# A change to a kernel

A Trainium2 kernel in Tile for eight cores. Each change is traced through the code before it is run; then its result is given, and at the end why.

## The inputs

From the reference program:

~~~python
kernel_name = 'mk_flamingo_gated_d1_seqx_r4_f8da83'
~~~

The reference program's inputs, by name, type and shape, before any split over the cores:

~~~text
x: bfloat16 [64, 128, 256]
ctx_1024: bfloat16 [64, 128, 256]
g_xattn: bfloat16 [1]
g_ffn: bfloat16 [1]
L0_ffn_w_router: bfloat16 [256, 16]
L0_ffn_b_router: bfloat16 [16]
L0_ffn_w1: bfloat16 [1024, 256]
L0_ffn_b1: bfloat16 [1024]
L0_ffn_w2: bfloat16 [256, 1024]
L0_ffn_b2: bfloat16 [256]
~~~

## The kernel

This version passes the check below.

~~~python
import numpy as np
from concourse import bass, mybir
from concourse.libnrt import get_dma_mask_from_physical, logical_to_physical_core_id, PhysicalAddress
BF = mybir.dt.bfloat16
F32 = mybir.dt.float32
ALU = mybir.AluOpType
AF = mybir.ActivationFunctionType
ENG = mybir.EngineType
NB, S, D, H, NH, NE = 8, 128, 256, 1024, 16, 16
NC = 8
BIG = -1.0e30
def input_shard_spec():
    sh = (("core_a", "core_b", "hbm"), None, None)
    return {"x": sh, "ctx_1024": sh}
def _consts(nc):
    import ml_dtypes
    ident = np.eye(128, dtype=np.float32)
    p = np.arange(128)
    par = np.stack([(p // 16) % 2 == 0, (p // 16) % 2 == 1], axis=1).astype(np.float32)
    ind = np.zeros((16, H), np.float32)
    for e in range(NE):
        ind[e, 64 * e:64 * (e + 1)] = 1.0
    return (
        nc.inline_tensor(ident.astype(ml_dtypes.bfloat16), "ident_c"),
        nc.inline_tensor(par, "par_c"),
        nc.inline_tensor(ind.astype(ml_dtypes.bfloat16), "ind_c"),
    )
def kernel(tc, ins, outs):
    nc = tc.nc
    out = outs[0]
    x_d, c_d = ins["x"], ins["ctx_1024"]
    ident_d, par_d, ind_d = _consts(nc)
    with (
        tc.sbuf_pool(name="const", bufs=1) as cp,
        tc.sbuf_pool(name="work", bufs=3) as wp,
        tc.sbuf_pool(name="pt", bufs=3) as ptp,
        tc.psum_pool(name="ps", bufs=2) as sp,
        tc.psum_pool(name="pm", bufs=1) as mp,
    ):
        ident = cp.tile([128, 128], BF, name="ident")
        par = cp.tile([128, 2], F32, name="par")
        ind = cp.tile([128, H], BF, name="ind")
        mks = [cp.tile([128, 128], BF, name=f"mk{i}") for i in range(3)]
        xt = [cp.tile([128, 2, D], BF, name=f"x{i}") for i in range(4)]
        vt = [cp.tile([128, 2, D + 16], BF, name=f"v{i}") for i in range(4)]
        w1n = cp.tile([128, 8, D], BF, name="w1n")
        w2n = cp.tile([128, 2, H], BF, name="w2n")
        wr = cp.tile([128, 2, NE], BF, name="wr")
        br = cp.tile([128, NE], BF, name="br")
        b2 = cp.tile([128, D], BF, name="b2")
        g = cp.tile([128, 2], BF, name="g")
        xv = x_d[:, :, :].rearrange("b s d -> s b d")
        cv = c_d[:, :, :].rearrange("b s d -> s b d")
        w1v = ins["L0_ffn_w1"][:, :].rearrange("(c p) d -> p c d", p=128)
        nc.scalar.dma_start(out=w1n[:, 0:4, :], in_=w1v[:, 0:4, :])
        nc.scalar.preload_act_table_set("natural_log_exp_and_others")
        nc.sync.dma_start(out=xt[0][:, 0, :], in_=xv[:, 0, :])
        nc.sync.dma_start(out=ident[:], in_=ident_d[:, :])
        nc.sync.dma_start(out=vt[0][:, 0, 0:D], in_=cv[:, 0, :])
        nc.sync.dma_start(out=xt[0][:, 1, :], in_=xv[:, 1, :])
        nc.sync.dma_start(out=par[:], in_=par_d[:, :])
        nc.sync.dma_start(out=w1n[:, 4:8, :], in_=w1v[:, 4:8, :])
        nc.sync.dma_start(out=vt[0][:, 1, 0:D], in_=cv[:, 1, :])
        nc.sync.dma_start(out=xt[1][:], in_=xv[:, 2:4, :])
        nc.sync.dma_start(out=w2n[:], in_=ins["L0_ffn_w2"][:, :].rearrange("(c p) h -> p c h", p=128))
        nc.gpsimd.memset(ind[:], 0.0)
        for i in range(4):
            nc.gpsimd.memset(vt[i][:, :, D:D + 16], 1.0)
        nc.gpsimd.dma_start(out=g[:, 0:1], in_=ins["g_xattn"][:].unsqueeze(0).to_broadcast([128, 1]))
        nc.gpsimd.dma_start(out=g[:, 1:2], in_=ins["g_ffn"][:].unsqueeze(0).to_broadcast([128, 1]))
        nc.gpsimd.dma_start(out=wr[:], in_=ins["L0_ffn_w_router"][:, :].rearrange("(c p) e -> p c e", p=128))
        nc.gpsimd.dma_start(out=b2[:], in_=ins["L0_ffn_b2"][:].unsqueeze(0).to_broadcast([128, D]))
        nc.sync.dma_start(out=vt[1][:, :, 0:D], in_=cv[:, 2:4, :])
        nc.sync.dma_start(out=xt[2][:], in_=xv[:, 4:6, :])
        nc.sync.dma_start(out=ind[1:17, :], in_=ind_d[:, :])
        nc.sync.dma_start(out=ind[0:1, :], in_=ins["L0_ffn_b1"][:].unsqueeze(0))
        nc.sync.dma_start(out=br[:], in_=ins["L0_ffn_b_router"][:].unsqueeze(0).to_broadcast([128, NE]))
        nc.sync.dma_start(out=vt[2][:, :, 0:D], in_=cv[:, 4:6, :])
        nc.sync.dma_start(out=xt[3][:], in_=xv[:, 6:8, :])
        nc.sync.dma_start(out=vt[3][:, :, 0:D], in_=cv[:, 6:8, :])
        tg = cp.tile([128, 2], F32, name="tg")
        eps = cp.tile([128, 1], F32, name="eps")
        ones = cp.tile([128, 128], BF, name="ones")
        wrf = cp.tile([128, 2, NE], F32, name="wrf")
        wrh = cp.tile([128, 2, 2, NE], BF, name="wrh")
        w1T = cp.tile([128, 2, H], BF, name="w1T")
        w2T = cp.tile([128, 8, D], BF, name="w2T")
        recv = cp.tile([128, NC, NB, D], BF, name="recv")
        yo = [cp.tile([128, D], BF, name=f"yo{b}") for b in range(NB)]
        mv1 = [cp.tile([128, 2, 2], F32, name=f"mv1_{i}") for i in range(4)]
        nm1 = [cp.tile([128, 2], F32, name=f"nm1_{i}") for i in range(4)]
        rs1 = [cp.tile([128, 2], F32, name=f"rs1_{i}") for i in range(4)]
        xh = [cp.tile([128, D], BF, name=f"xh{b}") for b in range(NB)]
        bank = {"o": "a", "tx": "a", "lp": "a", "mT": "c", "hp0": "b", "tq": "b", "hp1": "c", "y": "d"}
        def mtile(name, tag=None):
            return mp.tile([128, 512], F32, name=name, tag=tag or bank[name])
        def mtile_bf(name, tag=None):
            return mp.tile([128, 1024], BF, name=name, tag=tag or bank[name])
        def X(b):
            return xt[b // 2][:, b % 2, :]
        def V(b):
            return vt[b // 2][:, b % 2, :]
        st = {}
        def ln1_stats_v(i, js=(0, 1)):
            for j in js:
                s6 = wp.tile([128, 6], F32, name="s6")
                nc.vector.bn_stats(s6[:], xt[i][:, j, :])
                nc.vector.bn_aggr(mv1[i][:, j, :], s6[:])
            w = slice(js[0], js[-1] + 1)
            nc.vector.tensor_scalar(nm1[i][:, w], mv1[i][:, w, 0], -1.0, None, ALU.mult)
        def ln1_stats_a(i, js=(0, 1)):
            w = slice(js[0], js[-1] + 1)
            nc.scalar.activation(rs1[i][:, w], mv1[i][:, w, 1], AF.Ln, bias=eps[:])
            nc.scalar.activation(rs1[i][:, w], rs1[i][:, w], AF.Exp, scale=-0.5)
        def ln1_stats(i, js=(0, 1)):
            ln1_stats_v(i, js)
            ln1_stats_a(i, js)
        def mvn(v):
            if ("mvn", v) not in st:
                st["mvn", v] = wp.tile([128, 2, 2], F32, name="mvn")
            return st["mvn", v]
        def ln1_next(b):
            s6 = wp.tile([128, 6], F32, name="s6")
            nc.vector.bn_stats(s6[:], X(b))
            yield
            mv = mvn(b - 4)
            nc.vector.bn_aggr(mv[:, 1, :], s6[:])
            yield
            nm = wp.tile([128, 1], F32, name="nmn")
            nc.vector.tensor_scalar(nm[:], mv[:, 1, 0:1], -1.0, None, ALU.mult)
            st["nm", b] = nm
            yield
        def ln1_apply(b, eng):
            i, j = b // 2, b % 2
            if b >= 4:
                eng.tensor_scalar(xh[b][:], X(b), st.pop(("nm", b))[:], st.pop(("rs", b))[:], ALU.add, ALU.mult)
                return
            eng.tensor_scalar(xh[b][:], X(b), nm1[i][:, j:j + 1], rs1[i][:, j:j + 1], ALU.add, ALU.mult)
        def T_pe(b):
            p = mtile_bf("tq")
            for c in range(2):
                nc.tensor.transpose(p[:, 128 * c:128 * c + 128], xh[b][:, 128 * c:128 * c + 128], ident[:])
            for c in range(2):
                nc.tensor.transpose(p[:, 256 + 128 * c:384 + 128 * c], V(b)[:, 128 * c:128 * c + 128], ident[:])
            st["tq", b] = p
        def T_ev(b):
            p = st.pop(("tq", b))
            kT = wp.tile([128, 2, 128], BF, name="kT")
            qT = wp.tile([128, 2, 2, 128], BF, name="qT")
            pq = p[:, 0:256].rearrange("p (c q) -> p c q", c=2)
            nc.vector.tensor_scalar(qT[:, :, 0, :], pq, par[:, 0:1], None, ALU.mult)
            yield
            nc.vector.tensor_scalar(qT[:, :, 1, :], pq, par[:, 1:2], None, ALU.mult)
            yield
            nc.vector.tensor_copy(kT[:], p[:, 256:512].rearrange("p (c q) -> p c q", c=2))
            st["qk", b] = (qT, kT)
            yield
        def S_pe(b):
            qT, kT = st.pop(("qk", b))
            ss = [sp.tile([128, 8, 128], F32, name="s") for _ in range(2)]
            for c in range(2):
                for t in range(2):
                    for g2 in range(2):
                        r = 32 * (2 * t + g2)
                        nc.tensor.matmul(
                            ss[t][:, 4 * g2 + 2 * c:4 * g2 + 2 * c + 2, :],
                            lhsT=kT[r:r + 32, c, :], rhs=qT[r:r + 32, c, :, :],
                            start=True, stop=True, tile_position=(r, 0))
            for t in range(2):
                st["s", b, t] = ss[t]
        def S_exp(b, t):
            P = ptp.tile([128, 8, 128], BF, name=f"P{t}")
            nc.scalar.activation(P[:], st.pop(("s", b, t))[:], AF.Exp, scale=0.25)
            st["P", b, t] = P
        def S_mask(b, t):
            P = st["P", b, t]
            nc.gpsimd.affine_select(out=P[:], in_=P[:], pattern=[[0, 8], [1, 128]], compare_op=ALU.is_ge,
                                    fill=0.0, base=0, channel_multiplier=-1)
        def PV_pe(b, t):
            if t == 0:
                st["o", b] = mtile("o")
            o = st["o", b]
            P = st.pop(("P", b, t))
            for i in range(8):
                g2, c, eo = (i >> 2) & 1, (i >> 1) & 1, i & 1
                h = 8 * c + 2 * (2 * t + g2) + eo
                rhs = V(b)[:, 16 * h:D + 16].rearrange("p (n d) -> p n d", d=16)[:, ::(16 - h), :]
                nc.tensor.matmul(o[:, 32 * h:32 * h + 32], lhsT=P[:, i, :], rhs=rhs, start=True, stop=True)
        def PV_ev(b):
            o = st.pop(("o", b))
            ov = o[:].rearrange("p (h n d) -> p h n d", h=16, n=2)
            a = wp.tile([128, D], BF, name="a")
            rd = wp.tile([128, 16, 1], F32, name="rd")
            nc.vector.reciprocal(rd[:], ov[:, :, 1, 0:1])
            yield
            nc.vector.scalar_tensor_tensor(a[:].rearrange("p (h d) -> p h d", h=16), ov[:, :, 0, :], tg[:, 0:1],
                                           rd[:].to_broadcast([128, 16, 16]), ALU.mult, ALU.mult)
            yield
            x1 = wp.tile([128, D], BF, name="x1")
            nc.vector.tensor_tensor(x1[:], a[:], X(b), ALU.add)
            st["x1", b] = [x1]
            yield
            s6 = wp.tile([128, 6], F32, name="s6f")
            mv = mvn(b)
            nc.vector.bn_stats(s6[:], x1[:])
            yield
            nc.vector.bn_aggr(mv[:, 0, :], s6[:])
            st["x1", b] += [mv]
            yield
            x1b = wp.tile([128, D], BF, name="x1b")
            nc.vector.tensor_tensor(x1b[:], x1[:], b2[:], ALU.add)
            st["x1b", b] = x1b
            yield
        def PV_rs(b):
            mv = st["x1", b][1]
            n = 2 if b + 4 < NB else 1
            lnv = wp.tile([128, 2], F32, name="lnv")
            rr = wp.tile([128, 2], F32, name="rr")
            r2g = wp.tile([128, 1], F32, name="r2g")
            mk = mks[b % 3]
            nc.scalar.activation(lnv[:, 0:n], mv[:, 0:n, 1], AF.Ln, bias=eps[:])
            nc.scalar.activation(rr[:, 0:n], lnv[:, 0:n], AF.Exp, scale=-0.5)
            r2 = rr[:, 0:1]
            if n == 2:
                st["rs", b + 4] = rr[:, 1:2]
            st["x1", b] += [r2, mk, r2g]
            yield
            nc.scalar.activation(mk[:, 0:1], lnv[:, 0:1], AF.Exp, scale=0.5)
            nc.scalar.activation(mk[:, 32:33], mv[:, 0, 0:1], AF.Copy)
            nc.scalar.activation(r2g[:], rr[:, 0:1], AF.Copy, scale=tg[:, 1:2])
            yield
        def X_pe(b):
            x1 = st["x1", b][0]
            p = mtile_bf("tx")
            for c in range(2):
                nc.tensor.transpose(p[:, 128 * c:128 * c + 128], x1[:, 128 * c:128 * c + 128], ident[:])
            st["tx", b] = p
        def X_ev(b):
            xT = wp.tile([128, 2, 128], BF, name="xT")
            nc.vector.tensor_copy(xT[:], st.pop(("tx", b))[:, 0:256].rearrange("p (c q) -> p c q", c=2))
            st["xT", b] = xT
        def R_pe(b):
            xT = st["xT", b]
            lp = mtile("lp")
            for c in range(2):
                for l in range(2):
                    nc.tensor.matmul(lp[:, 0:16], lhsT=xT[:, c, :], rhs=wrh[:, l, c, :], start=(c + l == 0),
                                     stop=(c + l == 2))
            st["lp", b] = lp
        def R_ev(b):
            _, _, r2, mk, _ = st["x1", b]
            lg = wp.tile([128, 16], F32, name="lg")
            nc.vector.scalar_tensor_tensor(lg[:], st.pop(("lp", b))[:, 0:16], r2, br[:], ALU.mult, ALU.add)
            yield
            m8 = wp.tile([128, 8], F32, name="m8")
            nc.vector.max(m8[:], lg[:])
            yield
            nc.vector.tensor_scalar(mk[:, 1:17], lg[:], m8[:, 3:4], BIG, ALU.is_lt, ALU.mult)
            yield
        def M_pe(b):
            p = mtile_bf("mT")
            nc.tensor.transpose(p[:, 0:128], st["x1", b][3][:], ident[:])
            st["mT", b] = p
        def M_ev(b):
            mT = wp.tile([128, 128], BF, name="mTs")
            nc.vector.tensor_copy(mT[:], st.pop(("mT", b))[:, 0:128])
            st["mTs", b] = mT
        def F1_pe(b, half, jjs=(0, 1, 2, 3)):
            xT, mT = st["xT", b], st["mTs", b]
            if jjs[0] == 0:
                st["hp", b, half] = mtile(f"hp{half}")
            hp = st["hp", b, half]
            for jj in jjs:
                j = 4 * half + jj
                for c in range(2):
                    nc.tensor.matmul(hp[:, 128 * jj:128 * jj + 128], lhsT=w1T[:, c, 128 * j:128 * j + 128],
                                     rhs=xT[:, c, :], start=(c == 0), stop=False)
                nc.tensor.matmul(hp[:, 128 * jj:128 * jj + 128], lhsT=ind[:, 128 * j:128 * j + 128], rhs=mT[:],
                                 start=False, stop=True)
        def F1_ev(b, half):
            hT = wp.tile([128, 4, 128], BF, name=f"hT{half}")
            nc.scalar.activation(hT[:], st.pop(("hp", b, half))[:].rearrange("p (j q) -> p j q", j=4), AF.Relu)
            st["hT", b, half] = hT
        def F2_pe(b, half):
            if half == 0:
                st["y", b] = mtile("y")
            hT = st.pop(("hT", b, half))
            for jj in range(4):
                j = 4 * half + jj
                nc.tensor.matmul(st["y", b][:, 0:256], lhsT=hT[:, jj, :], rhs=w2T[:, j, :], start=(j == 0), stop=(j == 7))
        def F2_ev(b):
            _, _, _, _, r2g = st.pop(("x1", b))
            nc.vector.scalar_tensor_tensor(yo[b][:], st.pop(("y", b))[:, 0:256], r2g[:], st.pop(("x1b", b))[:], ALU.mult, ALU.add)
        def W1(k):
            p = mtile_bf("tw", "cd"[k])
            for c in range(2):
                for j in range(4):
                    nc.tensor.transpose(p[:, 512 * c + 128 * j:512 * c + 128 * j + 128],
                                        w1n[:, 4 * k + j, 128 * c:128 * c + 128], ident[:])
            yield
            nc.vector.tensor_copy(w1T[:, :, 512 * k:512 * k + 512], p[:].rearrange("p (c h) -> p c h", c=2))
            yield
        def W2(j2):
            p = mtile_bf("tw", "c")
            for jj in range(4):
                j = 4 * j2 + jj
                for c in range(2):
                    nc.tensor.transpose(p[:, 256 * jj + 128 * c:256 * jj + 128 * c + 128],
                                        w2n[:, c, 128 * j:128 * j + 128], ident[:])
            yield
            dst, src = w2T[:, 4 * j2:4 * j2 + 4, :], p[:].rearrange("p (j d) -> p j d", j=4)
            nc.scalar.copy(dst, src)
            yield
        def WS(k):
            p = mtile("ws", "d")
            for c in range(2):
                nc.tensor.matmul(p[:], lhsT=ones[:], rhs=w1T[:, c, 512 * k:512 * k + 512], start=(c == 0),
                                 stop=(c == 1))
            yield
            nc.scalar.activation(ind[32:33, 512 * k:512 * k + 512], p[32:33, :], AF.Copy, scale=-256.0)
            yield
        def WR():
            p = mtile("wc", "d")
            for c in range(2):
                nc.tensor.matmul(p[:, 0:16], lhsT=ones[:], rhs=wr[:, c, :], start=(c == 0), stop=(c == 1))
            yield
            for c in range(2):
                nc.vector.tensor_tensor(wrf[:, c, :], wr[:, c, :], p[:, 0:16], ALU.subtract)
            nc.vector.tensor_copy(wrh[:, 0, :, :], wrf[:])
            nc.vector.tensor_tensor(wrh[:, 1, :, :], wrf[:], wrh[:, 0, :, :], ALU.subtract)
            yield
        def gates():
            nc.vector.tensor_scalar(tg[:], tg[:], 1.0, None, ALU.add)
            nc.vector.reciprocal(tg[:], tg[:])
            nc.vector.tensor_scalar(tg[:], tg[:], -2.0, 1.0, ALU.mult, ALU.add)
        ovw = out[:, :, :].rearrange("(r b) s d -> s r b d", r=NC)
        phys = [logical_to_physical_core_id(n) for n in range(128)]
        def send(b):
            for arm in tc.SwitchCoreId([ENG.Pool, ENG.SP], n=128):
                r = arm.logical % 8
                root = phys[arm.logical - r]
                if r:
                    pa = PhysicalAddress.from_phys(root)
                    cc.remote_dma(recv[:, r, b, :], yo[b][:], remote_sem=cc.sems[b], pid=pa.pnc,
                                  routing_id=pa.rid, dma_engine_mask=get_dma_mask_from_physical(int(arm), root))
                else:
                    if b == 0:
                        cc.wait_entry_barrier(synchronizes=[])
                    nc.sync.dma_start(out=ovw[:, 0, b, :], in_=yo[b][:])
                    inc = sum(bin(get_dma_mask_from_physical(phys[arm.logical + q], root)).count("1")
                              for q in range(1, 8))
                    cc.wait_inc(cc.sems[b], inc, acquire=[recv[:, 1:8, b, :]])
                    nc.sync.dma_start(out=ovw[:, 1:8, b, :], in_=recv[:, 1:8, b, :])
        with tc.collective(replica_groups=[list(range(8))], shared_outs=[recv[:]], sems=NB) as cc:
            with tc.manual_schedule(engines={ENG.PE, ENG.Activation, ENG.DVE, ENG.Pool}):
                nc.vector.memset(eps[:], 1e-5)
                for m in mks:
                    nc.gpsimd.memset(m[:], 0.0)
                nc.vector.memset(ones[:], 1.0 / 256)
                def go(g, n=9):
                    for _ in range(n):
                        if next(g, 1):
                            break
                w10, w11, w20, w21, ws0, ws1, wc = W1(0), W1(1), W2(0), W2(1), WS(0), WS(1), WR()
                w10, w11, w20, w21, ws0, ws1, wc = W1(0), W1(1), W2(0), W2(1), WS(0), WS(1), WR()
                ln1_stats(0, (0,))
                ln1_apply(0, nc.vector)
                ln1_stats(0, (1,))
                T_pe(0)
                go(w10, 1)
                go(T_ev(0))
                ln1_apply(1, nc.vector)
                go(w10, 1)
                S_pe(0)
                S_exp(0, 0)
                S_mask(0, 0)
                nc.scalar.activation(tg[:], g[:], AF.Exp, scale=2.0)
                S_exp(0, 1)
                S_mask(0, 1)
                T_pe(1)
                go(w11, 1)
                go(T_ev(1))
                gates()
                go(w11, 1)
                S_pe(1)
                S_exp(1, 0)
                ln1_stats(1)
                ln1_apply(2, nc.gpsimd)
                S_mask(1, 0)
                S_exp(1, 1)
                ln1_apply(3, nc.gpsimd)
                S_mask(1, 1)
                go(ws0)
                PV_pe(0, 0)
                PV_pe(0, 1)
                go(wc, 1)
                go(w20)
                T_pe(2)
                pv = PV_ev(0)
                te = T_ev(2)
                ln = ln1_next(4)
                go(pv, 1)
                go(ln, 1)
                go(pv, 1)
                go(ln, 1)
                go(pv, 1)
                go(ln, 1)
                go(wc, 1)
                X_pe(0)
                go(pv, 1)
                X_ev(0)
                go(pv, 1)
                go(te)
                go(ws1)
                go(w21)
                S_pe(2)
                rs = PV_rs(0)
                go(rs, 1)
                R_pe(0)
                re = R_ev(0)
                S_exp(2, 0)
                S_mask(2, 0)
                go(re, 1)
                T_pe(3)
                te = T_ev(3)
                go(rs, 1)
                S_exp(2, 1)
                go(te, 1)
                go(re, 1)
                go(te, 1)
                go(re, 1)
                go(te, 1)
                M_pe(0)
                M_ev(0)
                nc.vector.tensor_scalar(b2[:], b2[:], tg[:, 1:2], None, ALU.mult)
                go(pv)
                go(ln1_next(5))
                for v in range(1, NB + 1):
                    hv, hs, ht = v < NB, v + 2 < NB, v + 3 < NB
                    pv = te = re = rs = iter(())
                    if hv:
                        PV_pe(v, 0)
                        PV_pe(v, 1)
                        pv = PV_ev(v)
                    go(pv, 3)
                    F1_pe(v - 1, 0)
                    F1_ev(v - 1, 0)
                    if v + 3 < NB:
                        ln1_apply(v + 3, nc.gpsimd)
                    if v + 1 < NB:
                        S_mask(v + 1, 1)
                    if v >= 3:
                        send(v - 3)
                    if hs:
                        S_pe(v + 2)
                    F1_pe(v - 1, 1, (0, 1))
                    if not hs:
                        F1_pe(v - 1, 1, (2, 3))
                    if hv:
                        X_pe(v)
                        go(pv, 2)
                        if v == 1:
                            go(ln1_next(6))
                            go(ln1_next(7))
                        X_ev(v)
                        rs = PV_rs(v)
                        go(rs, 1)
                    if hs:
                        F1_pe(v - 1, 1, (2, 3))
                    else:
                        F2_pe(v - 1, 0)
                    F1_ev(v - 1, 1)
                    go(rs, 1)
                    if hs:
                        S_exp(v + 2, 0)
                        S_mask(v + 2, 0)
                        S_exp(v + 2, 1)
                    if ht:
                        T_pe(v + 3)
                        te = T_ev(v + 3)
                    if hv:
                        R_pe(v)
                        re = R_ev(v)
                    go(te, 1)
                    go(re, 1)
                    go(te, 1)
                    go(re, 1)
                    go(te, 1)
                    go(re, 1)
                    go(pv)
                    if hs:
                        F2_pe(v - 1, 0)
                    F2_pe(v - 1, 1)
                    if hv:
                        M_pe(v)
                        M_ev(v)
                    F2_ev(v - 1)
                send(NB - 2)
                send(NB - 1)
~~~

## The check

Each version is built for the chip and then run in the instruction-level simulator with its race detector on. The run must end, and the outputs must be finite and agree with the reference within bounds. A version can fail by a data race, a semaphore race, a deadlock, NaN or inf, wrong values, a read of memory that it has not written, or a refusal by the build. The simulator fills memory that was never written with NaN and refuses most reads of bytes that still belong to an earlier tile. Tile gives a tile its slot at its first write; tiles of one tag take their slots in the order in which the code first writes them, while other ready work may be reordered; a deadlock over slots is found when the kernel is built. The race detector takes semaphore waits and drains, with what follows from them, as order. Queue order serves between TensorE's matmuls and transposes, except in the row-tile case below; on another engine it does not order a compute instruction's write after an earlier compute instruction's read, whatever the distance. It also counts as data races, when nothing orders them, two engines on one PSUM bank and 32-partition quadrant, reads included; two matmuls from different row tiles of one tiling mode into one bank and quadrant; and two Pool instructions in which different Q7 cores both read or both write the same 16 partitions, the cores being counted from each operand's start partition. A wait on an engine's compute instruction covers its earlier compute instructions. Most reads of SBUF or PSUM bytes last written under another tensor's name are refused, padding included.

## Change 1, to the kernel above

~~~diff
--- before.py
+++ after.py
@@ -309,7 +309,10 @@
                                         w2n[:, c, 128 * j:128 * j + 128], ident[:])
             yield
             dst, src = w2T[:, 4 * j2:4 * j2 + 4, :], p[:].rearrange("p (j d) -> p j d", j=4)
-            nc.scalar.copy(dst, src)
+            if j2 == 0:
+                nc.scalar.copy(dst, src)
+            else:
+                nc.vector.tensor_copy(dst, src)
             yield
         def WS(k):
             p = mtile("ws", "d")
@@ -320,7 +323,7 @@
             nc.scalar.activation(ind[32:33, 512 * k:512 * k + 512], p[32:33, :], AF.Copy, scale=-256.0)
             yield
         def WR():
-            p = mtile("wc", "d")
+            p = mtile("wc", "b")
             for c in range(2):
                 nc.tensor.matmul(p[:, 0:16], lhsT=ones[:], rhs=wr[:, c, :], start=(c == 0), stop=(c == 1))
             yield
@@ -384,16 +387,17 @@
                 go(w11, 1)
                 S_pe(1)
                 S_exp(1, 0)
+                go(wc, 1)
                 ln1_stats(1)
                 ln1_apply(2, nc.gpsimd)
                 S_mask(1, 0)
                 S_exp(1, 1)
                 ln1_apply(3, nc.gpsimd)
                 S_mask(1, 1)
+                go(wc, 1)
                 go(ws0)
                 PV_pe(0, 0)
                 PV_pe(0, 1)
-                go(wc, 1)
                 go(w20)
                 T_pe(2)
                 pv = PV_ev(0)
@@ -405,36 +409,40 @@
                 go(ln, 1)
                 go(pv, 1)
                 go(ln, 1)
-                go(wc, 1)
                 X_pe(0)
+                go(te, 1)
+                go(pv, 1)
+                go(te, 1)
                 go(pv, 1)
                 X_ev(0)
-                go(pv, 1)
-                go(te)
-                go(ws1)
-                go(w21)
-                S_pe(2)
+                go(te, 1)
                 rs = PV_rs(0)
                 go(rs, 1)
+                S_pe(2)
                 R_pe(0)
                 re = R_ev(0)
                 S_exp(2, 0)
                 S_mask(2, 0)
-                go(re, 1)
+                go(ln1_next(5))
                 T_pe(3)
                 te = T_ev(3)
-                go(rs, 1)
-                S_exp(2, 1)
+                go(re, 1)
                 go(te, 1)
                 go(re, 1)
                 go(te, 1)
                 go(re, 1)
                 go(te, 1)
+                go(rs, 1)
+                go(ws1, 1)
+                go(w21, 1)
+                go(ws1, 1)
+                S_exp(2, 1)
+                nc.vector.tensor_scalar(b2[:], b2[:], tg[:, 1:2], None, ALU.mult)
                 M_pe(0)
                 M_ev(0)
-                nc.vector.tensor_scalar(b2[:], b2[:], tg[:, 1:2], None, ALU.mult)
+                go(w21, 1)
+                go(ln1_next(6))
                 go(pv)
-                go(ln1_next(5))
                 for v in range(1, NB + 1):
                     hv, hs, ht = v < NB, v + 2 < NB, v + 3 < NB
                     pv = te = re = rs = iter(())
@@ -460,7 +468,6 @@
                         X_pe(v)
                         go(pv, 2)
                         if v == 1:
-                            go(ln1_next(6))
                             go(ln1_next(7))
                         X_ev(v)
                         rs = PV_rs(v)
~~~

### Trace

**Step 1. The diff, hunk by hunk.**
- `W2`: for `j2 == 0` the evacuation stays `nc.scalar.copy`. For `j2 == 1` it becomes `nc.vector.tensor_copy(dst, src)`, from a PSUM tile of tag "c" to `w2T[:, 4:8, :]`.
- `WR`: its PSUM tile moves from tag "d" to tag "b", shared with `tq` and `hp0`.
- Prologue: the first `go(wc, 1)` (matmuls) moves to just after `S_exp(1, 0)`, and the second (DVE subtracts) to just before `go(ws0)`.
- After `X_pe(0)`: the three parts of `T_ev(2)` are interleaved with the statistics of `PV_ev(0)`. `go(ws1)` and `go(w21)` leave this place, and `S_pe(2)` follows the first `go(rs, 1)`.
- `ln1_next(5)` moves up to after `S_mask(2, 0)`, and `ln1_next(6)` moves out of the loop to before `go(pv)`. They touch tags `s6`, `mvn`, `nmn`.
- Late prologue: `go(rs, 1)`, `go(ws1, 1)`, `go(w21, 1)`, `go(ws1, 1)`, `S_exp(2, 1)`, the b2 scale, `M_pe(0)`, `M_ev(0)`, then the second `go(w21, 1)`.

**Step 2. Legality of the new copy.** Is `nc.vector.tensor_copy(dst, src)` legal? The source is bf16 in PSUM, [128, 4, 256], one 2 KiB bank. The destination is bf16 in SBUF with the same shape. The Trainium skill's PSUM page lets VectorE read any dtype there at element alignment. `W1` makes the same kind of copy from `p[:].rearrange(...)`. Both sides hold 1024 elements, so the operands are sound.

**Step 3. Tag "b" with WR added.** There is one slot. The first writes run `T_pe(0)`, `T_pe(1)`, `wc`, `T_pe(2)`, `T_pe(3)`. Does each predecessor's last reader precede the next writer in the code?
- `go(T_ev(1))` finishes before the `wc` matmuls.
- The two DVE subtracts that read `p[:, 0:16]` stand before `go(ws0)`, and `T_pe(2)` comes later.
- `T_ev(2)` has its three steps at the three `go(te, 1)` around `X_ev(0)`, ahead of `T_pe(3)`.
- `T_ev(3)` also gets three, before the loop's `F1_pe(0, 0)` takes `hp0`.

The chain on "b" is therefore open at no point.

**Step 4. WR's data.** `wr` comes from a gpsimd DMA, and `ones` from the DVE memset at the start. `wrh` is written by the second `go(wc, 1)`, and `R_pe(0)` reads it later. DVE's place between `ln1_stats(1)` and `PV_ev(0)` holds no wait that points forward: the matmuls stand behind `S_pe(1)`, whose slots are freed by `S_exp(0, 0)` and `S_exp(0, 1)`.

**Step 5. Tag "a" and the PV/T interleave.** `X_pe(0)` follows three `go(pv, 1)`: reciprocal, `a`, `x1`. The two readers of `o` are finished by then, and `st["x1", 0]` exists. The fourth and fifth `go(pv, 1)` do bn_stats and bn_aggr, so `st["x1", 0]` holds `[x1, mv]` when `PV_rs(0)` reads index 1. The `ln` generator for batch 4 has had its three steps, so `mv[:, 1, :]` is written. `X_ev(0)` empties `tx` before `R_pe(0)` writes `lp`. `S_pe(2)` finds `("qk", 2)` because the third `te` step has run. Nothing is missing here.

**Step 6. Slots of `mvn` and `nmn`, three each.**
- `mvn(0)`, `mvn(1)`, `mvn(2)` are first written by `ln1_next(4)`, `(5)`, `(6)`. `mvn(3)` comes in trip v=1. It needs `mvn(0)` free, whose last reader is `mk[:, 32:33]` in the second `go(rs, 1)`, already passed.
- `nmn` for 4, 5, 6 fills three slots, and 7 reuses the slot of 4. In v=1 `ln1_apply(4, nc.gpsimd)` stands before `go(ln1_next(7))`, so the reader comes first.

Neither tag turns back on itself.

**Step 7. Tag "d".** `W1(1)` is emptied by the second `go(w11, 1)`. Then `ws0` writes and its ACT copy reads, all in `go(ws0)`. Next `go(ws1, 1)` writes and the second `go(ws1, 1)` reads on ACT, before `S_exp(2, 1)`. The first `y` tile comes in the loop. The `w21` transposes between the two touch only "c", so this tag is orderly.

**Step 8. Tag "c" around w21.** `mp` has `bufs=1`, and `W2` takes `p = mtile_bf("tw", "c")`. `bank["mT"]` is also "c". The code order is:
1. `go(w21, 1)`: PE transposes of `w2n` into the "c" tile, stopping at the first `yield`.
2. `go(ws1, 1)`, `S_exp(2, 1)`, b2 scale.
3. `M_pe(0)`: `p = mtile_bf("mT")`, with a PE transpose as its first write.
4. `M_ev(0)`: DVE `tensor_copy(mT[:], ...)` reading that tile.
5. `go(w21, 1)`: DVE `tensor_copy` reading the `w21` tile.

Can the `mT` tile get its slot at item 3? The single slot belongs to the `w21` tile until all its accessors are done, the item 5 copy among them. The item 3 transpose therefore waits for the item 5 copy.

Can item 5 run first? It is on `nc.vector` because of this change, and `manual_schedule` names `ENG.DVE`, so DVE keeps the written order and item 5 stands behind item 4. Item 4 reads `("mT", 0)` and so needs item 3. The ring is M_pe(0) → w21 copy → M_ev(0) → M_pe(0).

**Step 9. Does anything open the ring?** A second slot would, but `tc.psum_pool(name="pm", bufs=1)` gives one. Another bank would, but both names resolve to "c". Reordering on DVE would, but the manual schedule covers that engine. Had the copy stayed on ScalarE, DVE's queue would not tie it behind `M_ev(0)`; the first hunk moved exactly `j2 == 1` to DVE. The old code ran `go(w21)` whole, before `S_pe(2)`, so both tiles' lives were disjoint. The `w21` generator has exactly two stages, so its first `go(w21, 1)` cannot include the copy.

**Step 10. Remaining places.** The b2 scale precedes `go(pv)`, which now does only the `x1b` add, so `b2` is scaled before use. `w2T[:, 4:8, :]` is first read by `F2_pe(0, 1)` in v=1, later than its copy. `ind` row 32 of the second half is written before `F1_pe(0, 1)`. The sends and their semaphores are untouched.

**Step 11. Weighing.** The only fault found is the slot cycle on tag "c". It exists on every schedule, since DVE order and slot order are both fixed by the code, and it is met while building, before any simulated access. The forecast is a deadlock over the one "c" slot among `M_pe(0)`, `M_ev(0)` and the late `w21` copy.

Verdict before the run: it deadlocks (chance of passing: 3 in 100).

### Result

The version deadlocked.

~~~text
concourse.bass_interp.DeadlockException: Deadlock detected!
Tile mT_435 (needed by I-436, InstMatmult from kernel.py::262) is waiting for a slot of tag 'c' of pool 'pm' (bufs=1); all of that tag's slots are held by tw_422.
If the tiles on a line above must be live at the same time, raise bufs= for their tag or give some of them another tag.
Core 0, ins I-438, InstTensorCopy from kernel.py::266 deadlocked waiting for instruction I-436, InstMatmult from kernel.py::262 to complete in instruction I-438
Core 0, ins I-439, InstTensorCopy from kernel.py::315 deadlocked waiting for instruction I-438, InstTensorCopy from kernel.py::266 to start in instruction I-439
Core 0, ins I-441, InstBNStats from kernel.py::124 deadlocked waiting for instruction I-439, InstTensorCopy from kernel.py::315 to start in instruction I-441
Core 0, ins I-443, InstBNStatsAggregate from kernel.py::127 deadlocked waiting for instruction I-441, InstBNStats from kernel.py::124 to complete in instruction I-443
Core 0, ins I-445, InstTensorScalarPtr from kernel.py::130 deadlocked waiting for instruction I-443, InstBNStatsAggregate from kernel.py::127 to complete in instruction I-445
Core 0, ins I-447, InstTensorTensor from kernel.py::211 deadlocked waiting for instruction I-445, InstTensorScalarPtr from kernel.py::130 to start in instruction I-447
Core 0, ins I-449, InstMatmult from kernel.py::188 deadlocked waiting for instruction I-436, InstMatmult from kernel.py::262 to start in instruction I-449
Core 0, ins I-450, InstMatmult from kernel.py::188 deadlocked waiting for instruction I-449, InstMatmult from kernel.py::188 to start in instruction I-450
Core 0, ins I-451, InstMatmult from kernel.py::188 deadlocked waiting for instruction I-450, InstMatmult from kernel.py::188 to start in instruction I-451
Core 0, ins I-451, InstMatmult from kernel.py::188 deadlocked waiting for instruction I-449, In
~~~

## Trying a fix

Step 8 found this fault. Its `mT` tile is mT_435, first written by I-436; its `w21` tile is tw_422, holder of the slot; items 4 and 5 are I-438 and I-439. The message is cut at I-451. The late `go(w21, 1)` must precede `M_pe(0)`.

~~~diff
--- before.py
+++ after.py
@@ -439,7 +439,7 @@
                 S_exp(2, 1)
                 nc.vector.tensor_scalar(b2[:], b2[:], tg[:, 1:2], None, ALU.mult)
+                go(w21, 1)
                 M_pe(0)
                 M_ev(0)
-                go(w21, 1)
                 go(ln1_next(6))
                 go(pv)
~~~

The DVE copy of `w21` then waits only for transposes that stand earlier on PE, so it frees the slot of tag "c" for `M_pe(0)`, and `M_ev(0)` follows. The copy stays on DVE and no tile or byte is added. `w2T` and `ind` are still complete before their readers. Tags "a", "b", "d", `mvn` and `nmn` keep readers ahead of the next writers. The remaining risk is a fault after the prologue that the deadlock hid; none shows in the code. Chance of passing: 94 in 100.

The patched version passed the check.

The run confirms that the deadlock is gone and that no second fault shows in the check; the patched version was not run on a chip. The patch cures the fault and gives up only the copy's place behind `M_ev(0)`. "must precede `M_pe(0)`" is too strong: on DVE, a place between `M_pe(0)` and `M_ev(0)` would open the ring by step 8's own edges. No other hunk was tested alone.

## Why change 1 failed

The deciding rule is that a slot stays with its tile until the tile's last reader, while an engine under `manual_schedule` keeps its written order. The first half comes from the message and `bufs=1`, the second from the kernel's engine list.

Before the change `go(w21)` ran both stages before `S_pe(2)`, with the copy on ScalarE, so the two tiles were never live together.

On a chip. The build stops while the instructions are being ordered, so no program exists and nothing reaches a chip.

The trace in hindsight. The forecast of the trace was right. Step 8 decided it and step 9 tested what could open the ring; both hold. The failing run bears out that the slot is not released early and that DVE is not reordered. The patched version passes with the copy still on DVE, which bears out that its place was at fault, not the engine alone. The remark in step 9 that a ScalarE copy would not be tied behind `M_ev(0)` follows from the code but was not run.

To carry over. When a change moves the last reader of a tile past the first write of the tile that needs its slot, check that the reader waits, by data or by its engine's written order, for nothing that waits for that next tile. Placing the reader before that first write is one safe way, not the only one. Check this above all where the change also moves the evacuation to the engine, held to written order, that reads that next tile.
